# A change to a kernel

A Trainium2 kernel in Tile for eight cores. Each change is traced through the code before it is run; then its result is given, and at the end why.

## The inputs

From the reference program:

~~~python
kernel_name = 'mk_macaron_d1_jaxref_r8_359144'
~~~

The reference program's inputs, by name, type and shape, before any split over the cores:

~~~text
L0_attn_x: bfloat16 [2, 1024, 128]
L0_attn_Wq: bfloat16 [16, 128, 64]
L0_attn_Wk: bfloat16 [16, 128, 64]
L0_attn_Wv: bfloat16 [16, 128, 64]
L0_attn_Wo: bfloat16 [1024, 128]
L0_attn_gamma: bfloat16 [128]
L0_attn_beta: bfloat16 [128]
L0_ffn_shared_w1: bfloat16 [512, 128]
L0_ffn_shared_b1: bfloat16 [512]
L0_ffn_shared_w2: bfloat16 [128, 512]
L0_ffn_shared_b2: bfloat16 [128]
L0_ffn_router_w: bfloat16 [8, 128]
L0_ffn_router_b: bfloat16 [8]
L0_ffn_spec_w1: bfloat16 [8, 512, 128]
L0_ffn_spec_b1: bfloat16 [8, 512]
L0_ffn_spec_w2: bfloat16 [8, 128, 512]
L0_ffn_spec_b2: bfloat16 [8, 128]
~~~

## The kernel

This version passes the check below.

~~~python
from contextlib import ExitStack
from concourse import mybir, bass
F32 = mybir.dt.float32
BF = mybir.dt.bfloat16
U32 = mybir.dt.uint32
AF = mybir.ActivationFunctionType
OP = mybir.AluOpType
ENG = mybir.EngineType
GROUPS = [list(range(8))]
ALL = ("core_a", "core_b", "hbm")
def input_shard_spec():
    return {
        "L0_attn_x": (None, ALL, None),
        "L0_attn_Wq": (ALL, None, None),
        "L0_attn_Wk": (ALL, None, None),
        "L0_attn_Wv": (ALL, None, None),
        "L0_attn_Wo": (ALL, None),
    }
def kernel(tc, ins, outs):
    nc = tc.nc
    PS = bass.MemoryType.PSUM
    with (
        tc.tile_pool(name="const", bufs=1) as cp,
        tc.tile_pool(name="hbuf", bufs=7) as hp,
        tc.tile_pool(name="pbuf", bufs=4) as pp,
        tc.tile_pool(name="ps", bufs=2, space=PS) as ps_s,
        tc.tile_pool(name="pw", bufs=2, space=PS) as ps_w,
        tc.tile_pool(name="po", bufs=2, space=PS) as ps_o,
        tc.manual_schedule(engines={ENG.PE, ENG.Activation, ENG.DVE, ENG.Pool, ENG.SP}),
    ):
        Kernel(nc, tc, ins, outs, cp, hp, pp, ps_s, ps_w, ps_o).run()
class Kernel:
    def __init__(self, nc, tc, ins, outs, cp, hp, pp, ps_s, ps_w, ps_o):
        self.nc, self.tc, self.ins, self.out = nc, tc, ins, outs[0]
        self.cp, self.hp, self.pp, self.ps_s, self.ps_w, self.ps_o = cp, hp, pp, ps_s, ps_w, ps_o
        self.uid = 0
    def T(self, shape, dt, name):
        self.uid += 1
        return self.cp.tile(shape, dt, name=f"{name}_{self.uid}")
    def loads(self):
        nc, ins, T = self.nc, self.ins, self.T
        self.x0 = T([128, 2, 128], BF, "x0")
        nc.sync.dma_start(out=self.x0[:], in_=ins["L0_attn_x"].rearrange("b p d -> p b d"))
        w1_s, w2_s = ins["L0_ffn_shared_w1"], ins["L0_ffn_shared_w2"]
        w1_e, w2_e = ins["L0_ffn_spec_w1"], ins["L0_ffn_spec_w2"]
        self.w1raw, self.w2 = [None] * 9, [None] * 9
        def tr1(lo, hi):
            t = T([128, (hi - lo) * 512], BF, "w1T")
            src = w1_s[:, :] if lo == 0 else w1_e[lo - 1 : hi - 1].rearrange("e f d -> (e f) d")
            nc.sync.dma_start_transpose(out=t[:], in_=src)
            for e in range(lo, hi):
                self.w1raw[e] = t[:, (e - lo) * 512 : (e - lo + 1) * 512]
        def tr2(lo, hi):
            t = T([128, 4, (hi - lo) * 128], BF, "w2T")
            src = w2_s[:, :] if lo == 0 else w2_e[lo - 1 : hi - 1].rearrange("e d f -> (e d) f")
            nc.sync.dma_start_transpose(out=t[:], in_=src)
            for e in range(lo, hi):
                self.w2[e] = t[:, :, (e - lo) * 128 : (e - lo + 1) * 128]
        self.w1p = T([128, 9, 512], BF, "w1p")
        self.rw = T([8, 128], BF, "rw")
        self.rb = T([8, 1], BF, "rb")
        self.zero = T([128, 512], BF, "zero")
        nc.vector.memset(self.zero[:], 0.0)
        self.b2 = T([128, 128], BF, "b2")
        nc.vector.memset(self.b2[:], 0.0)
        nc.scalar.dma_start(out=self.rw[:], in_=ins["L0_ffn_router_w"][:, :])
        nc.scalar.dma_start(out=self.rb[:], in_=ins["L0_ffn_router_b"].rearrange("(e o) -> e o", o=1))
        for lo in (1, 3, 5, 7):
            tr1(lo, lo + 2)
        tr2(1, 5)
        tr1(0, 1)
        tr2(5, 9)
        tr2(0, 1)
        self.wq, self.wk, self.wv = (T([128, 2, 64], BF, n) for n in ("wq", "wk", "wv"))
        self.wo = T([128, 128], BF, "wo")
        nc.sync.dma_start(out=self.wq[:], in_=ins["L0_attn_Wq"].rearrange("h d e -> d h e"))
        nc.sync.dma_start(out=self.wk[:], in_=ins["L0_attn_Wk"].rearrange("h d e -> d h e"))
        nc.sync.dma_start(out=self.wv[:], in_=ins["L0_attn_Wv"].rearrange("h d e -> d h e"))
        nc.sync.dma_start(out=self.wo[:], in_=ins["L0_attn_Wo"][:, :])
        self.gam, self.bet = T([128, 128], BF, "gam"), T([128, 128], BF, "bet")
        nc.sync.dma_start(out=self.gam[:], in_=ins["L0_attn_gamma"].rearrange("(o d) -> o d", o=1).to_broadcast([128, 128]))
        nc.sync.dma_start(out=self.bet[:], in_=ins["L0_attn_beta"].rearrange("(o d) -> o d", o=1).to_broadcast([128, 128]))
    def consts(self):
        nc, ins, T = self.nc, self.ins, self.T
        self.ident = T([128, 128], BF, "ident")
        nc.vector.memset(self.ident[:], 0.0)
        self.amat = T([128, 128], BF, "amat")
        nc.vector.memset(self.amat[:], 0.0)
        self.mhalf = T([128, 2], F32, "mhalf")
        nc.vector.memset(self.mhalf[:], -0.5)
        self.vaug = [T([128, 8, 2, 65], BF, f"vaug{b}") for b in range(2)]
        self.xnb = [T([128, 128], BF, f"xnb{b}") for b in range(2)]
        self.combp = [T([128, 128], BF, f"combp{b}") for b in range(2)]
        for b in range(2):
            nc.vector.memset(self.xnb[b][:, 127:128], 1.0)
            nc.vector.memset(self.combp[b][:], 0.0)
            nc.vector.memset(self.combp[b][:, 8:9], 1.0)
        i = self.ident[:]
        a = self.amat[:]
        nc.gpsimd.affine_select(out=a, in_=a, pattern=[[0, 128]], compare_op=OP.not_equal, fill=-1.0, base=-127, channel_multiplier=1)
        nc.gpsimd.affine_select(out=a, in_=a, pattern=[[-1, 128]], compare_op=OP.not_equal, fill=1.0, base=0, channel_multiplier=1)
        nc.gpsimd.affine_select(out=i, in_=i, pattern=[[-1, 128]], compare_op=OP.not_equal, fill=1.0, base=0, channel_multiplier=1)
        nc.gpsimd.dma_start(out=self.w1p[127:128, 0, :], in_=ins["L0_ffn_shared_b1"].rearrange("(o f) -> o f", o=1))
        nc.gpsimd.dma_start(out=self.w1p[127:128, 1:9, :], in_=ins["L0_ffn_spec_b1"].rearrange("(o e) f -> o e f", o=1))
        self.iota8 = T([128, 2, 2, 8], F32, "iota8")
        nc.gpsimd.iota(self.iota8[:], pattern=[[0, 4], [1, 8]], base=0, channel_multiplier=0, allow_small_or_imprecise_dtypes=True)
        for b in range(2):
            nc.vector.memset(self.vaug[b][:, :, :, 64:65], 1.0)
        warm = T([128, 1], F32, "warm")
        nc.scalar.activation(warm[:], self.mhalf[:, 0:1], AF.Gelu_apprx_tanh)
    def router(self):
        nc, ins, T = self.nc, self.ins, self.T
        rwf, r127 = T([8, 128], F32, "rwf"), T([8, 1], F32, "r127")
        nc.gpsimd.tensor_copy(r127[:], self.rw[:, 127:128])
        nc.gpsimd.tensor_scalar(rwf[:], self.rw[:], r127[:], None, op0=OP.subtract)
        nc.gpsimd.tensor_copy(rwf[:, 127:128], self.rb[:])
        rhl = T([8, 2, 128], BF, "rhl")
        nc.gpsimd.tensor_copy(rhl[:, 0, :], rwf[:])
        nc.gpsimd.tensor_tensor(rhl[:, 1, :], rwf[:], rhl[:, 0, :], op=OP.subtract)
        nc.gpsimd.dma_start(out=self.b2[0:8, :], in_=ins["L0_ffn_spec_b2"][:, :])
        nc.gpsimd.dma_start(out=self.b2[8:9, :], in_=ins["L0_ffn_shared_b2"].rearrange("(o d) -> o d", o=1))
        self.rhl = rhl
    def router_T(self):
        nc, T, rhl = self.nc, self.T, self.rhl
        prt = self.ps_w.tile([128, 2, 8], BF, name="prt", tag="w")
        for k in range(2):
            nc.tensor.transpose(prt[:, k, :], rhl[:, k, :], self.ident[0:8, 0:8])
        self.rT = T([128, 2, 8], BF, "rT")
        nc.vector.tensor_copy(self.rT[:], prt[:])
    def rstd(self, srcs, eps):
        nc, T = self.nc, self.T
        n = len(srcs)
        mv = T([128, n, 2], F32, "mv")
        for i, s in enumerate(srcs):
            st = T([128, 6], F32, "st")
            nc.vector.bn_stats(st[:], s)
            nc.vector.bn_aggr(mv[:, i, :], st[:])
        rs = T([128, n], F32, "rs")
        ve = T([128, n], F32, "ve")
        nc.vector.tensor_scalar_add(ve[:], mv[:, :, 1], eps)
        nc.gpsimd.tensor_tensor(rs[:], ve[:], self.mhalf[:, 0:n], op=OP.pow)
        return [(mv[:, i, 0:1], rs[:, i : i + 1]) for i in range(n)]
    def normal(self, out, src, m):
        self.nc.vector.tensor_scalar(out, src, m[0], m[1], op0=OP.subtract, op1=OP.mult)
    def transposed(self, src, out):
        pt = self.ps_w.tile([128, 128], BF, name="pt", tag="w")
        self.nc.tensor.transpose(pt[:], src, self.ident[:])
        self.nc.vector.tensor_copy(out, pt[:])
    def logits(self, xnT, n):
        nc, T = self.nc, self.T
        pl = self.ps_w.tile([128, n, 8], F32, name="pl", tag="w")
        m8, ix = T([128, n, 8], F32, "m8"), T([128, n, 8], U32, "ix")
        for i in range(n):
            for k in range(2):
                nc.tensor.matmul(pl[:, i, :], lhsT=xnT[i][:], rhs=self.rT[:, k, :], start=(k == 0), stop=(k == 1))
        lg = T([128, n, 8], F32, "lg")
        nc.vector.tensor_copy(lg[:], pl[:])
        for i in range(n):
            nc.vector.max(m8[:, i, :], lg[:, i, :])
            nc.vector.max_index(ix[:, i, :], m8[:, i, :], lg[:, i, :])
        ixf, df = T([128, n, 2], F32, "ixf"), T([128, n], F32, "df")
        nc.vector.tensor_tensor(df[:], m8[:, :, 0], m8[:, :, 1], op=OP.subtract)
        nc.vector.tensor_copy(ixf[:], ix[:, :, 0:2])
        eq = T([128, n, 2, 8], F32, "eq")
        wide = ixf[:].rearrange("p n (k o) -> p n k o", o=1).to_broadcast([128, n, 2, 8])
        nc.vector.tensor_tensor(eq[:], self.iota8[:, 0:n], wide, op=OP.is_equal)
        return df, eq
    def gate_weights(self, df, eq, n, halves, by_exp):
        nc, T = self.nc, self.T
        th, gw = T([128, n], F32, "th"), T([128, n, 2], F32, "gw")
        if by_exp:
            e1 = T([128, n], F32, "e1")
            nc.scalar.activation(th[:], df[:], AF.Exp, scale=-1.0)
            nc.vector.tensor_scalar(e1[:], th[:], 2.0, 2.0, op0=OP.mult, op1=OP.add)
            nc.vector.reciprocal(gw[:, :, 0], e1[:])
            nc.vector.tensor_tensor(gw[:, :, 1], gw[:, :, 0], th[:], op=OP.mult)
        else:
            nc.scalar.activation(th[:], df[:], AF.Tanh, scale=0.5)
            nc.vector.tensor_scalar(gw[:, :, 0], th[:], 0.25, 0.25, op0=OP.mult, op1=OP.add)
            nc.vector.tensor_scalar(gw[:, :, 1], th[:], -0.25, 0.25, op0=OP.mult, op1=OP.add)
        comb = T([128, n, 8], F32, "comb")
        cTs = {}
        wide = gw[:].rearrange("p n (k o) -> p n k o", o=1).to_broadcast([128, n, 2, 8])
        nc.vector.tensor_tensor(eq[:], eq[:], wide, op=OP.mult)
        nc.vector.tensor_tensor(comb[:], eq[:, :, 0, :], eq[:, :, 1, :], op=OP.add)
        for i, b in enumerate(halves):
            nc.gpsimd.tensor_copy(self.combp[b][:, 0:8], comb[:, i, :])
        return {b: comb[:, i, :] for i, b in enumerate(halves)}
    def gate_transposes(self, halves):
        nc = self.nc
        out = {}
        for b in halves:
            cT = self.T([128, 128], BF, "cT")
            self.transposed(self.combp[b][:], cT[:])
            out[b] = cT
        return out
    def warm(self, n):
        if n:
            pz = self.ps_s.tile([128, 512], F32, name="pz", tag="s")
            for _ in range(n):
                self.nc.tensor.matmul(pz[:], lhsT=self.zero[:, 0:128], rhs=self.zero[:], start=True, stop=True)
    def prep(self, e, on_act, tag="w"):
        nc = self.nc
        pw = (self.ps_w if tag == "w" else self.ps_o).tile([128, 512], F32, name="pw", tag=tag)
        nc.tensor.matmul(pw[:], lhsT=self.amat[:], rhs=self.w1raw[e], start=True, stop=True)
        if on_act:
            nc.scalar.copy(self.w1p[0:127, e, :], pw[0:127, :])
        else:
            nc.vector.tensor_copy(self.w1p[0:127, e, :], pw[0:127, :])
    def up(self, es, xnT, n):
        ph = self.ps_s.tile([128, 4 * len(es), n], F32, name="ph", tag="s")
        for k, e in enumerate(es):
            for c in range(4):
                self.nc.tensor.matmul(ph[:, 4 * k + c, :], lhsT=self.w1p[:, e, c * 128 : (c + 1) * 128], rhs=xnT, start=True, stop=True)
        return ph
    def gelu(self, ph, es, n):
        hb = self.hp.tile([128, 4 * len(es), n], BF, name="hb", tag="h")
        self.nc.scalar.activation(hb[:], ph[:], AF.Gelu_apprx_tanh)
        return hb
    def down(self, hb, es, b, cT):
        nc = self.nc
        py = self.ps_o.tile([128, len(es), 128], F32, name="py", tag="o")
        for k, e in enumerate(es):
            for c in range(4):
                nc.tensor.matmul(py[:, k, :], lhsT=hb[:, 4 * k + c, :], rhs=self.w2[e][:, c, :], start=(c == 0), stop=(c == 3 and e > 0))
            if e == 0:
                nc.tensor.matmul(py[:, k, :], lhsT=cT[b][:], rhs=self.b2[:], start=False, stop=True)
        return py
    def add_up(self, py, es, b, comb, src, acc, last):
        for k, e in enumerate(es):
            base = src if e == 1 else acc
            scale = 0.5 if e == 0 else comb[b][:, e - 1 : e]
            self.nc.vector.scalar_tensor_tensor(last if e == 0 else acc, py[:, k, :], scale, base, op0=OP.mult, op1=OP.add)
    def ffn1(self, open_collective):
        T, es = self.T, self.EXPERTS
        src = {b: self.x0[:, b, :] for b in range(2)}
        xnT = [T([128, 128], BF, "xnT1") for _ in range(2)]
        up = lambda b, k: self.up(es[k], xnT[b][:], 128)
        self.warm(8)
        ms = [self.rstd([src[b]], 1e-5)[0] for b in range(2)]
        self.router()
        h, ph = {}, {}
        self.normal(self.xnb[0][:, 0:127], src[0][:, 0:127], ms[0])
        self.transposed(self.xnb[0][:], xnT[0][:])
        self.prep(1, True)
        self.normal(self.xnb[1][:, 0:127], src[1][:, 0:127], ms[1])
        self.prep(2, False, "o")
        self.transposed(self.xnb[1][:], xnT[1][:])
        self.prep(3, True, "o")
        self.prep(4, False)
        ph[0] = up(0, 0)
        h[0, 0] = self.gelu(ph[0], es[0], 128)
        self.prep(5, False, "o")
        ph[1] = up(0, 1)
        h[0, 1] = self.gelu(ph[1], es[1], 128)
        self.prep(6, False)
        self.router_T()
        self.prep(7, True, "o")
        self.prep(8, False, "o")
        de = self.logits(xnT, 2)
        ph[2] = up(0, 2)
        h[0, 2] = self.gelu(ph[2], es[2], 128)
        comb = self.gate_weights(*de, 2, [0, 1], False)
        self.nc.gpsimd.tensor_scalar(self.b2[0:8, :], self.b2[0:8, :], 2.0, None, op0=OP.mult)
        self.cc = open_collective()
        ph[3] = up(0, 3)
        h[0, 3] = self.gelu(ph[3], es[3], 128)
        acc = T([128, 2, 128], F32, "x1")
        self.x1 = {b: acc[:, b, :] for b in range(2)}
        cT, py = {}, {}
        def mm(b, k):
            py[b, k] = self.down(h[b, k], es[k], b, cT)
        def add(b, k):
            self.add_up(py[b, k], es[k], b, comb, src[b], self.x1[b], self.x1[b])
        def up1(b, k):
            h[b, k] = self.gelu(up(b, k), es[k], 128)
        mm(0, 0)
        add(0, 0)
        mm(0, 1)
        add(0, 1)
        self.prep(0, True)
        self.warm(1)
        cT.update(self.gate_transposes([0, 1]))
        up1(0, 4)
        up1(1, 0)
        mm(0, 2)
        add(0, 2)
        up1(1, 1)
        mm(0, 3)
        add(0, 3)
        mm(0, 4)
        add(0, 4)
        up1(1, 2)
        m = self.rstd([self.x1[0]], 1e-5)[0]
        mm(1, 0)
        self.fold_T()
        self.ln2(0, m)
        up1(1, 3)
        mm(1, 1)
        self.ln2_send(0)
        add(1, 0)
        self.fold()
        add(1, 1)
        up1(1, 4)
        self.load_table(AF.Exp)
        for k in (2, 3, 4):
            mm(1, k)
            add(1, k)
        self.warm(2)
    def load_table(self, func):
        self.nc.scalar.activation(self.T([128, 1], F32, "tab")[:], self.mhalf[:, 0:1], func)
    def fold_T(self):
        nc = self.nc
        self.wqT, self.wkT = self.T([128, 2, 128], BF, "wqT"), self.T([128, 128], BF, "wkT")
        nc.gpsimd.memset(self.wqT[:], 0.0)
        pt = self.ps_w.tile([128, 128], BF, name="pt", tag="w")
        nc.tensor.transpose(pt[:], self.wq[:].rearrange("p h e -> p (h e)"), self.ident[:])
        for h in range(2):
            hs = slice(h * 64, (h + 1) * 64)
            nc.vector.tensor_copy(self.wqT[hs, h, :], pt[hs, :])
        self.transposed(self.wk[:].rearrange("p h e -> p (h e)"), self.wkT[:])
    def fold(self):
        nc = self.nc
        pm = self.ps_w.tile([128, 2, 128], F32, name="pm", tag="w")
        for h in range(2):
            nc.tensor.matmul(pm[:, h, :], lhsT=self.wqT[:, h, :], rhs=self.wkT[:], start=True, stop=True)
        self.wm = self.T([128, 2, 128], BF, "wm")
        nc.vector.tensor_copy(self.wm[:], pm[:])
    def ln2(self, b, m):
        self.xn2[b] = self.T([128, 128], BF, "xn2")
        self.normal(self.xn2[b][:], self.x1[b], m)
    def ln2_send(self, b):
        s = self.T([128, 128], BF, "xsend")
        self.transposed(self.xn2[b][:], s[:])
        n = self.cc.remote_dma_broadcast_einops(self.xa[b][:], s[:], remote_sem=self.cc.sems[b], repeat="R p f -> S p R f")
        self.cc.wait_inc(self.cc.sems[b], n, acquire=[self.xa[b][:]])
    def qkv(self, b, half, what, on_act=False):
        nc = self.nc
        xT = self.xa[b][:].rearrange("p r t -> p (r t)")
        sl = slice(half * 512, (half + 1) * 512)
        copy = nc.scalar.copy if on_act else nc.vector.tensor_copy
        if what != "v":
            pq = self.ps_w.tile([128, 4, 128], F32, name="pq", tag="w")
            nc.tensor.matmul(pq[:], lhsT=self.wm[:, what, :], rhs=xT[:, sl], start=True, stop=True)
            copy(self.qm[b][:, half * 4 : half * 4 + 4, what, :], pq[:])
        else:
            pv = self.ps_w.tile([128, 4, 128], F32, name="pv", tag="w")
            for i in range(4):
                t0 = half * 4 + i
                nc.tensor.matmul(pv[:, i, :], lhsT=xT[:, t0 * 128 : (t0 + 1) * 128], rhs=self.wv[:].rearrange("p h e -> p (h e)"), start=True, stop=True)
            copy(self.vaug[b][:, half * 4 : half * 4 + 4, :, 0:64], pv[:].rearrange("p i (h e) -> p i h e", h=2))
    def scores(self, b, u):
        j, t0, t1 = u
        nc = self.nc
        s = self.ps_s.tile([128, 4, 256], F32, name="s", tag="s")
        for i in range(t0, t1):
            nc.tensor.matmul(s[:, i - t0, :], lhsT=self.xa[b][:, i, :], rhs=self.qm[b][:, j].rearrange("p h s -> p (h s)"), start=True, stop=True)
        return s
    def probs(self, u, s):
        j, t0, t1 = u
        nc, n = self.nc, t1 - t0
        p = self.pp.tile([128, n, 2, 128], BF, name="p", tag="P")
        nc.scalar.activation(p[:].rearrange("p n h s -> p n (h s)"), s[:, 0:n, :], AF.Exp, scale=0.125)
        if t1 == j + 1:
            d = p[:, n - 1]
            nc.gpsimd.affine_select(out=d, in_=d, pattern=[[0, 2], [1, 128]], compare_op=OP.is_ge, fill=0.0, base=0, channel_multiplier=-1)
        return p
    def av(self, b, u, p):
        j, t0, t1 = u
        nc = self.nc
        if j % 2 == 0 and t0 == 0:
            self.o = self.ps_o.tile([128, 2, 2, 65], F32, name="o", tag="o")
        for i in range(t0, t1):
            for h in range(2):
                nc.tensor.matmul(self.o[:, j % 2, h, :], lhsT=p[:, i - t0, h, :], rhs=self.vaug[b][:, i, h, :], start=(j % 2 == 0 and h == 0 and i == 0), stop=(j % 2 == 1 and h == 1 and i == j))
    def norm(self, b, m):
        nc, o = self.nc, self.o
        rz = self.T([128, 2, 2], F32, "rz")
        nc.vector.reciprocal(rz[:], o[:, :, :, 64])
        ob = self.T([128, 2, 2, 64], BF, "ob")
        nc.vector.tensor_tensor(ob[:], o[:, :, :, 0:64], rz[:].rearrange("p a (h o) -> p a h o", o=1).to_broadcast([128, 2, 2, 64]), op=OP.mult)
        return ob
    def turn(self, ob):
        nc = self.nc
        pt = self.ps_w.tile([128, 2, 128], BF, name="pto", tag="w")
        for k in range(2):
            nc.tensor.transpose(pt[:, k, :], ob[:, k].rearrange("p h e -> p (h e)"), self.ident[:])
        oT = self.T([128, 2, 128], BF, "oT")
        nc.vector.tensor_copy(oT[:], pt[:])
        return oT
    def project(self, b, m, oT):
        nc = self.nc
        py = self.ps_w.tile([128, 2, 128], F32, name="pyo", tag="w")
        for k in range(2):
            nc.tensor.matmul(py[:, k, :], lhsT=oT[:, k, :], rhs=self.wo[:], start=True, stop=True)
        nc.vector.tensor_copy(self.ysend[b][:, 2 * m : 2 * m + 2, :], py[:])
    def send_y(self, b):
        n = self.cc.remote_dma_broadcast_einops(self.yr[b][:], self.ysend[b][:], remote_sem=self.cc.sems[2 + b], rearrange="R P S F -> S P R F")
        self.cc.wait_inc(self.cc.sems[2 + b], n, acquire=[self.yr[b][:]])
    def attention(self, order, fillers):
        units = []
        for b, j in order:
            units += [(b, (j, 0, j + 1))] if j < 4 else [(b, (j, 0, 4)), (b, (j, 4, j + 1))]
        n = len(units)
        S = {0: self.scores(*units[0])}
        P = {}
        later = []
        for i in range(n + 2):
            if i < n:
                P[i] = self.probs(units[i][1], S[i])
            if i + 1 < n:
                S[i + 1] = self.scores(*units[i + 1])
            for due in [x for x in later if x[0] <= i]:
                due[1]()
                later.remove(due)
            for f in fillers.get(i, []):
                f()
            if i >= 2:
                b, u = units[i - 2]
                self.av(b, u, P[i - 2])
                if u[0] % 2 == 1 and u[2] == u[0] + 1:
                    self.after_pair(b, u[0] // 2, i, later)
        return [f for _, f in later]
    def after_pair(self, b, m, i, later):
        ob = self.norm(b, m)
        cell = {}
        def one():
            cell["oT"] = self.turn(ob)
        def two():
            self.project(b, m, cell["oT"])
        later += [(i + 2, one), (i + 3, two)]
    def ysum(self, b):
        nc = self.nc
        py = self.ps_w.tile([128, 128], F32, name="pys", tag="w")
        for r in range(8):
            nc.tensor.matmul(py[:], lhsT=self.ident[:], rhs=self.yr[b][:, r, :], start=(r == 0), stop=(r == 7))
        y = self.T([128, 128], F32, "y")
        nc.vector.tensor_tensor(y[:], py[:], self.xn2[b][:], op=OP.add)
        return y
    def ln3(self, b, y):
        nc, T = self.nc, self.T
        (m,) = self.rstd([y[:]], 1e-3)
        yn = T([128, 128], F32, "yn")
        nc.vector.scalar_tensor_tensor(yn[:], y[:], m[0], self.gam[:], op0=OP.subtract, op1=OP.mult)
        self.x2[b] = T([128, 128], F32, "x2")
        nc.vector.scalar_tensor_tensor(self.x2[b][:], yn[:], m[1], self.x1b[b][:], op0=OP.mult, op1=OP.add)
    def ln4(self, b):
        (m,) = self.rstd([self.x2[b][:]], 1e-5)
        self.normal(self.xnb[b][:, 0:127], self.x2[b][:, 0:127], m)
    def ln4_T(self, b):
        self.xnT2[b] = self.T([128, 128], BF, "xnT2")
        self.transposed(self.xnb[b][:], self.xnT2[b][:])
    def finish(self, b, osend):
        nc = self.nc
        n = self.cc.remote_dma_broadcast_einops(self.orec[b][:], osend[:], remote_sem=self.cc.sems[4 + b], repeat="R p f -> S p R f")
        self.cc.wait_inc(self.cc.sems[4 + b], n, acquire=[self.orec[b][:]])
        nc.sync.dma_start(out=self.out[b].rearrange("(r p) d -> p r d", p=128), in_=self.orec[b][:])
    def ffn2(self, b, ph, pieces):
        T, es = self.T, self.EXPERTS
        acc, osend = T([128, 128], F32, "x3"), T([128, 128], BF, "osend")
        de = self.logits([self.xnT2[b]], 1)
        hb, cT = {}, {}
        for k in range(5):
            hb[k] = self.gelu(ph[k], es[k], 128)
            if k == 0:
                comb = self.gate_weights(*de, 1, [b], False)
            if k + 2 < 5:
                ph[k + 2] = self.up(es[k + 2], self.xnT2[b][:], 128)
            if k == 2:
                cT = self.gate_transposes([b])
            py = self.down(hb[k], es[k], b, cT)
            for f in pieces.get(k, []):
                f()
            self.add_up(py, es[k], b, comb, self.x2[b][:], acc[:], osend[:])
        return osend
    EXPERTS = ([1, 2], [3, 4], [5, 6], [7, 8], [0])
    def run(self):
        T, tc = self.T, self.tc
        two = lambda shape, dt, name: [T(shape, dt, name + str(b)) for b in range(2)]
        self.xn2, self.x1b, self.x2, self.xnT2, self.x3 = ({} for _ in range(5))
        self.xa, self.yr, self.orec, self.ysend = (two([128, 8, 128], BF, n) for n in ("xa", "yr", "orec", "ysend"))
        self.qm = two([128, 8, 2, 128], BF, "qm")
        self.loads()
        self.consts()
        shared = [t[:] for t in self.xa + self.yr + self.orec]
        with ExitStack() as stack:
            self.ffn1(lambda: stack.enter_context(tc.collective(replica_groups=GROUPS, shared_outs=shared, sems=6)))
            m1 = self.rstd([self.x1[1]], 1e-5)[0]
            for w, act in ((0, True), (1, True), ("v", False)):
                self.qkv(0, 0, w, act)
            Q = lambda b, half, w: (lambda: self.qkv(b, half, w))
            st = {}
            def l2():
                self.ln2(1, m1)
                self.ln2_send(1)
                for b in range(2):
                    self.x1b[b] = T([128, 128], F32, "x1b")
                    self.nc.gpsimd.tensor_tensor(self.x1b[b][:], self.x1[b], self.bet[:], op=OP.add)
            up = lambda b, k: self.up(self.EXPERTS[k], self.xnT2[b][:], 128)
            rest = self.attention(
                [(0, j) for j in range(8)] + [(1, j) for j in (2, 3, 4, 5, 6, 7, 0, 1)],
                {
                    0: [Q(0, 1, 0)],
                    1: [Q(0, 1, 1), l2],
                    2: [Q(0, 1, "v")],
                    6: [Q(1, 0, 0)],
                    7: [Q(1, 0, 1)],
                    8: [Q(1, 0, "v")],
                    10: [Q(1, 1, 0)],
                    11: [Q(1, 1, 1)],
                    14: [Q(1, 1, "v")],
                    16: [lambda: self.send_y(0)],
                    19: [lambda: st.update(y=self.ysum(0)), lambda: self.ln3(0, st["y"])],
                    20: [lambda: self.ln4(0)],
                    22: [lambda: self.ln4_T(0)],
                },
            )
            self.load_table(AF.Gelu_apprx_tanh)
            ph = {0: up(0, 0)}
            rest[0]()
            ph[1] = up(0, 1)
            for f in rest[1:]:
                f()
            self.send_y(1)
            osend = self.ffn2(0, ph, {4: [lambda: st.update(y=self.ysum(1))]})
            self.finish(0, osend)
            self.warm(6)
            self.ln3(1, st["y"])
            self.ln4(1)
            self.ln4_T(1)
            osend = self.ffn2(1, {0: up(1, 0), 1: up(1, 1)}, {})
            self.finish(1, osend)
~~~

## The check

Each version is built for the chip and then run in the instruction-level simulator with its race detector on. The run must end, and the outputs must be finite and agree with the reference within bounds. A version can fail by a data race, a semaphore race, a deadlock, NaN or inf, wrong values, a read of memory that it has not written, or a refusal by the build. The simulator fills memory that was never written with NaN and refuses most reads of bytes that still belong to an earlier tile. Tile gives a tile its slot at its first write; tiles of one tag take their slots in the order in which the code first writes them, while other ready work may be reordered; a deadlock over slots is found when the kernel is built. The race detector takes semaphore waits and drains, with what follows from them, as order. Queue order serves between TensorE's matmuls and transposes, except in the row-tile case below; on another engine it does not order a compute instruction's write after an earlier compute instruction's read, whatever the distance. It also counts as data races, when nothing orders them, two engines on one PSUM bank and 32-partition quadrant, reads included; two matmuls from different row tiles of one tiling mode into one bank and quadrant; and two Pool instructions in which different Q7 cores both read or both write the same 16 partitions, the cores being counted from each operand's start partition. A wait on an engine's compute instruction covers its earlier compute instructions. Most reads of SBUF or PSUM bytes last written under another tensor's name are refused, padding included.

## Change 1, to the kernel above

~~~diff
--- before.py
+++ after.py
@@ -106,6 +106,7 @@
         nc.gpsimd.iota(self.iota8[:], pattern=[[0, 4], [1, 8]], base=0, channel_multiplier=0, allow_small_or_imprecise_dtypes=True)
         for b in range(2):
             nc.vector.memset(self.vaug[b][:, :, :, 64:65], 1.0)
+        nc.vector.memset(self.osend[0][:, 128:130], 0.0)
         warm = T([128, 1], F32, "warm")
         nc.scalar.activation(warm[:], self.mhalf[:, 0:1], AF.Gelu_apprx_tanh)
     def router(self):
@@ -375,10 +376,10 @@
                 nc.tensor.matmul(self.o[:, j % 2, h, :], lhsT=p[:, i - t0, h, :], rhs=self.vaug[b][:, i, h, :], start=(j % 2 == 0 and h == 0 and i == 0), stop=(j % 2 == 1 and h == 1 and i == j))
     def norm(self, b, m):
         nc, o = self.nc, self.o
-        rz = self.T([128, 2, 2], F32, "rz")
-        nc.vector.reciprocal(rz[:], o[:, :, :, 64])
+        rz = self.rz[:, b, m]
+        nc.vector.reciprocal(rz, o[:, :, :, 64])
         ob = self.T([128, 2, 2, 64], BF, "ob")
-        nc.vector.tensor_tensor(ob[:], o[:, :, :, 0:64], rz[:].rearrange("p a (h o) -> p a h o", o=1).to_broadcast([128, 2, 2, 64]), op=OP.mult)
+        nc.vector.tensor_tensor(ob[:], o[:, :, :, 0:64], rz.rearrange("p a (h o) -> p a h o", o=1).to_broadcast([128, 2, 2, 64]), op=OP.mult)
         return ob
     def turn(self, ob):
         nc = self.nc
@@ -450,14 +451,71 @@
     def ln4_T(self, b):
         self.xnT2[b] = self.T([128, 128], BF, "xnT2")
         self.transposed(self.xnb[b][:], self.xnT2[b][:])
-    def finish(self, b, osend):
-        nc = self.nc
+    def in_range(self):
+        nc, T = self.nc, self.T
+        rz = self.rz[:].rearrange("p b m a h -> p (b m a h)")
+        c, e = T([128, 32], F32, "c"), T([128, 32], F32, "e")
+        nc.vector.tensor_scalar(c[:], rz, 1e-20, 1e20, op0=OP.max, op1=OP.min)
+        nc.vector.tensor_tensor(e[:], c[:], rz, op=OP.is_equal)
+        nc.vector.tensor_reduce(self.osend[0][:, 128:129], e[:], axis=mybir.AxisListType.X, op=OP.min)
+    def all_in_range(self):
+        nc, T = self.nc, self.T
+        f = T([128, 1], BF, "f")
+        nc.vector.tensor_reduce(f[:], self.orec[0][:, :, 128], axis=mybir.AxisListType.X, op=OP.min)
+        pf = self.ps_w.tile([1, 1], F32, name="pf", tag="w")
+        nc.tensor.matmul(pf[:], lhsT=f[:], rhs=self.combp[0][:, 8:9], start=True, stop=True)
+        cnt = T([1, 1], mybir.dt.int32, "cnt")
+        nc.vector.tensor_copy(cnt[:], pf[:])
+        return cnt
+    def guarded_attention(self, b, amask):
+        nc, T = self.nc, self.T
+        for j in range(8):
+            if j % 2 == 0:
+                self.o = self.ps_o.tile([128, 2, 2, 65], F32, name="o", tag="o")
+            for h in range(2):
+                s = self.ps_s.tile([128, 8, 128], F32, name="s", tag="s")
+                for i in range(0, j + 1, 4):
+                    k = min(i + 4, j + 1)
+                    nc.tensor.matmul(s[:, i:k, :], lhsT=self.qm[b][:, j, h, :], rhs=self.xa[b][:, i:k, :], start=True, stop=True)
+                nc.vector.tensor_tensor(s[:, j, :], s[:, j, :], amask[:], op=OP.add)
+                m = self.hp.tile([128, 2], F32, name="m", tag="m")
+                nc.vector.tensor_reduce(m[:, 0:1], s[:, 0 : j + 1, :], axis=mybir.AxisListType.XY, op=OP.max)
+                nc.vector.tensor_scalar(m[:, 1:2], m[:, 0:1], -0.125, None, op0=OP.mult)
+                p = self.pp.tile([128, 8, 128], BF, name="pg", tag="P")
+                nc.scalar.activation(p[:, 0 : j + 1, :], s[:, 0 : j + 1, :], AF.Exp, scale=0.125, bias=m[:, 1:2])
+                pt = self.ps_w.tile([128, 8, 128], BF, name="ptg", tag="w")
+                for i in range(j + 1):
+                    nc.tensor.transpose(pt[:, i, :], p[:, i, :], self.ident[:])
+                pT = self.pp.tile([128, 8, 128], BF, name="pTg", tag="P")
+                nc.vector.tensor_copy(pT[:, 0 : j + 1, :], pt[:, 0 : j + 1, :])
+                for i in range(j + 1):
+                    nc.tensor.matmul(self.o[:, j % 2, h, :], lhsT=pT[:, i, :], rhs=self.vaug[b][:, i, h, :], start=(j % 2 == 0 and h == 0 and i == 0), stop=(j % 2 == 1 and h == 1 and i == j))
+            if j % 2 == 1:
+                self.project(b, j // 2, self.turn(self.norm(b, j // 2)))
+    def again(self, shared):
+        nc, tc = self.nc, self.tc
+        amask = self.T([128, 128], F32, "amask")
+        nc.gpsimd.memset(amask[:], 0.0)
+        nc.gpsimd.affine_select(out=amask[:], in_=amask[:], pattern=[[-1, 128]], compare_op=OP.is_ge, fill=-3e38, base=0, channel_multiplier=1)
+        for b in range(2):
+            self.guarded_attention(b, amask)
+        with tc.collective(replica_groups=GROUPS, shared_outs=shared, sems=6) as self.cc:
+            for b in range(2):
+                self.send_y(b)
+            for b in range(2):
+                self.ln3(b, self.ysum(b))
+                self.ln4(b)
+                self.ln4_T(b)
+                self.ffn2(b, {k: self.up(self.EXPERTS[k], self.xnT2[b][:], 128) for k in range(2)}, {})
+                self.finish(b)
+    def finish(self, b):
+        nc, osend = self.nc, self.osend[b]
         n = self.cc.remote_dma_broadcast_einops(self.orec[b][:], osend[:], remote_sem=self.cc.sems[4 + b], repeat="R p f -> S p R f")
         self.cc.wait_inc(self.cc.sems[4 + b], n, acquire=[self.orec[b][:]])
-        nc.sync.dma_start(out=self.out[b].rearrange("(r p) d -> p r d", p=128), in_=self.orec[b][:])
+        nc.sync.dma_start(out=self.out[b].rearrange("(r p) d -> p r d", p=128), in_=self.orec[b][:, :, 0:128])
     def ffn2(self, b, ph, pieces):
         T, es = self.T, self.EXPERTS
-        acc, osend = T([128, 128], F32, "x3"), T([128, 128], BF, "osend")
+        acc, osend = T([128, 128], F32, "x3"), self.osend[b]
         de = self.logits([self.xnT2[b]], 1)
         hb, cT = {}, {}
         for k in range(5):
@@ -471,15 +529,17 @@
             py = self.down(hb[k], es[k], b, cT)
             for f in pieces.get(k, []):
                 f()
-            self.add_up(py, es[k], b, comb, self.x2[b][:], acc[:], osend[:])
-        return osend
+            self.add_up(py, es[k], b, comb, self.x2[b][:], acc[:], osend[:, 0:128])
     EXPERTS = ([1, 2], [3, 4], [5, 6], [7, 8], [0])
     def run(self):
         T, tc = self.T, self.tc
         two = lambda shape, dt, name: [T(shape, dt, name + str(b)) for b in range(2)]
         self.xn2, self.x1b, self.x2, self.xnT2, self.x3 = ({} for _ in range(5))
         self.xa, self.yr, self.orec, self.ysend = (two([128, 8, 128], BF, n) for n in ("xa", "yr", "orec", "ysend"))
+        self.orec[0] = T([128, 8, 130], BF, "orec0")
         self.qm = two([128, 8, 2, 128], BF, "qm")
+        self.rz = T([128, 2, 4, 2, 2], F32, "rz")
+        self.osend = [T([128, 130], BF, "osend0"), T([128, 128], BF, "osend1")]
         self.loads()
         self.consts()
         shared = [t[:] for t in self.xa + self.yr + self.orec]
@@ -522,11 +582,14 @@
             for f in rest[1:]:
                 f()
             self.send_y(1)
-            osend = self.ffn2(0, ph, {4: [lambda: st.update(y=self.ysum(1))]})
-            self.finish(0, osend)
+            self.ffn2(0, ph, {2: [self.in_range], 4: [lambda: st.update(y=self.ysum(1))]})
+            self.finish(0)
             self.warm(6)
             self.ln3(1, st["y"])
             self.ln4(1)
             self.ln4_T(1)
-            osend = self.ffn2(1, {0: up(1, 0), 1: up(1, 1)}, {})
-            self.finish(1, osend)
+            self.ffn2(1, {0: up(1, 0), 1: up(1, 1)}, {3: [lambda: st.update(n=self.all_in_range())]})
+            self.finish(1)
+        n = self.nc.values_load(st["n"][0:1, 0:1], min_val=0, max_val=128)
+        with tc.If(n < 128):
+            self.again(shared)
~~~

### Trace

1. The hunks in order.
   - `consts`: a DVE memset of `osend[0][:, 128:130]`.
   - `norm`: `rz` becomes the slice `self.rz[:, b, m]`.
   - New `in_range` and `all_in_range`: DVE reductions, one matmul into a `[1, 1]` tile of tag "w", and an int32 copy.
   - New `guarded_attention` and `again`: tags "s", "o", "w", "P", a new tag "m" in `hp`, and a second collective with six semaphores.
   - `finish` and `ffn2`: `osend` is kept per half, and the output reads `orec[b][:, :, 0:128]`.
   - `run`: `orec[0]` becomes `[128, 8, 130]`, with new `self.rz` and `self.osend`, two new pieces, and `values_load` with `tc.If(n < 128)` after the first collective.

2. Is `self.osend` there when `consts` touches it? `self.osend = [...]` stands before `self.loads()` and `self.consts()`, so the Python name exists. The memset writes columns 128 and 129, 4 bytes in bf16. Later `in_range` rewrites column 128 and `add_up` with `last=osend[:, 0:128]` writes the rest at e == 0. All 130 columns are written under this name before `finish(0)` sends `osend[:]`; column 129 has only the memset.

3. Are the slices of `rz` complete before `in_range` reads all 32? The shape is [128, 2, 4, 2, 2], so `self.rz[:, b, m]` is [128, 2, 2], matching `o[:, :, :, 64]`. First trip: b = 0, j = 1 gives m = 0. Middle: b = 0, j = 7 gives m = 3. The order for b = 1 is 2,3,4,5,6,7,0,1, which gives m = 1, 2, 3, 0. That is eight writes of four values, 32 in all. `after_pair` calls `norm` at once and defers only `turn` and `project`, so the last `norm` is traced at i = n + 1 of `attention`, before `ffn2(0, ...)`. Every element is written.

4. What value does the flag take? `c` clamps rz to [1e-20, 1e20] and `is_equal` gives 1.0 where nothing was clamped. Each denominator includes the diagonal key, masked scores contribute 0, and up to 1024 unshifted exponentials of normalised inputs stay far inside 1e±20. The min is 1.0, exact in bf16. Both reductions are min, so nothing accumulates in low precision, although their outputs are bf16. A builder check that refused any bf16 reduction output would stop here; no printed line shows one.

5. Does the payload fit its destination? `osend[0]` is [128, 130] and `orec[0]` [128, 8, 130], so "R p f -> S p R f" puts rank R at byte offset R·260: 0 first, 780 for rank 3, 1820 for rank 7, ending at 2080. Each is a multiple of 4. For b = 1 the row is still 256 bytes. `shared` is built after `self.orec[0]` is replaced, so it names the new tile. The old `orec0` tile is never accessed, so never needs a slot. The output DMA takes 128 of 130 columns, the right rows for `out`.

6. Can `all_in_range` read `orec[0]` too early? It is called at k = 3 of `ffn2(1, ...)`, after `finish(0)`, whose `wait_inc(self.cc.sems[4 + b], n, acquire=[self.orec[b][:]])` acquires the whole tile. The DVE read of [128, 8] with step 130 depends on that acquire, as the output DMA does. Cross-core cycle? Each core sends half 0 before this point, and that send needs nothing from half 1's finish. No cycle.

7. Is the count matmul legal? lhsT `f` is [128, 1], rhs `combp[0][:, 8:9]` is [128, 1] holding 1.0 from `consts`; `gate_weights` rewrites only columns 0:8. The output is one fp32 in a "w" bank, with start and stop set, giving 128. VectorE reads PSUM and writes int32 to SBUF, which the Trainium skill allows. The two-slot tag "w" gets `pf` after the gate transpose, whose copy frees its slot; k = 4 needs no further "w" tile.

8. Is the loaded value uniform? Every core reads all eight ranks' flags, so every core gets the same n. With n = 128, `n < 128` is false everywhere, and no core enters the second collective alone. The load follows the ExitStack and depends on `cnt`, a tracked write.

9. The branch must still build. `s` is [128, 8, 128] fp32 = 4096 bytes, two banks, the same as the old `[128, 4, 256]`. Totals are 4 + 2 + 2 = 8 banks. Matmuls over i:k cover at most 4·128 = 512 columns: j = 0 gives 128, j = 4 gives 512 and 128, j = 7 gives 512 twice. Each stays within a bank, as the PSUM page of the Trainium skill demands. `ptg` is 8·128·2 = 2048 bytes, one bank. `pg` and `pTg` are 2048 bytes, equal to the earlier maximum of tag "P".

10. Operand legality there: the mask add has one PSUM input and one SBUF input, with an fp32 PSUM output. The XY reduce gives [128, 1]. Exp takes an fp32 [128, 1] bias. GpSimd touches only `amask` in SBUF. All operands start at partition 0.

11. Slot cycles in the branch? Per (j, h), `s` is freed after Exp, `pg` after the transposes, `pTg` after the AV matmuls, `m` after Exp. At j odd, `turn` and `project` use "w" in sequence. Before `ffn2`, two `up` tiles fill both "s" slots; gelu of k = 0 frees one before `up` of k = 2. `ysum` precedes them. No cycle over slots appears.

12. Reuse of buffers by the second collective: `guarded_attention` reads `xa` before that collective is entered; `yr` and `orec` are passed as `shared_outs`, so readiness is signalled again. Whether a collective inside `tc.If` is accepted under `manual_schedule` is not in any printed line; the verdict cannot rest on it.

13. Weighing. No certain fault was met. The riskiest new access is the DVE read of column 128 of `orec[0]`, closed by `wait_inc` with `acquire=[self.orec[b][:]]`; the residual risk is a build refusal over the conditional collective. The forecast is that the version passes with the branch untaken.

Verdict before the run: it passes the check (chance of passing: 70 in 100).

### Result

The version passed the check.

## Why change 1 passed

A near version read memory that it had not written, or went out of bounds:

~~~text
concourse.bass_interp.WorkerFailure: Worker process crashed during simulation: 1 (exit code 1), 2 (exit code 1), 3 (exit code 1), 5 (exit code 1)
Worker 1 raised RuntimeError: Attempt to read data for sbuf tensor osend0_13_126 (id: 17) accessed memory that's partially uninitialized
(The other workers' errors are in this exception's `raised`, and on stderr.)
~~~

From that version to this one:

~~~diff
--- before.py
+++ after.py
@@ -107,4 +107,5 @@
         for b in range(2):
             nc.vector.memset(self.vaug[b][:, :, :, 64:65], 1.0)
+        nc.vector.memset(self.osend[0][:, 128:130], 0.0)
         warm = T([128, 1], F32, "warm")
         nc.scalar.activation(warm[:], self.mhalf[:, 0:1], AF.Gelu_apprx_tanh)
~~~

The easiest place to break is the widened send tile. `T([128, 130], BF, "osend0")` is sent whole by `remote_dma_broadcast_einops(self.orec[b][:], osend[:], ...)`, so all 130 columns are read. `add_up` writes `osend[:, 0:128]` and `in_range` writes `self.osend[0][:, 128:129]`. Column 129 has one writer, `nc.vector.memset(self.osend[0][:, 128:130], 0.0)`, which runs in `consts`, long before `finish(0)`.

The near version differs only by that memset. Its message names `osend0_13_126` and "partially uninitialized": 129 columns written, one never. The message names no instruction, but the broadcast in `finish` is the only line that reads `osend[0]`, and it reads the whole tile. The rule comes from the check and the message: in most reads, this send's included, every byte read must have been written, padding included. The original kernel had a 128-column `osend`, fully written by `add_up`, with no padding.

No printed line reads received column 129: the output takes `[:, :, 0:128]` and the count takes column 128. On a chip the missing memset would therefore likely send only unread garbage (not run). The flag's path holds because `acquire=[self.orec[b][:]]` orders the later DVE read of column 128 after the announced count.

The trace in hindsight. Step 2 decided it: all 130 columns of `osend[0]` are written before `finish(0)`, and column 129 "has only the memset". Step 13 ranks the `orec[0]` read as riskiest instead; the near run shows that column 129 was a real edge.

Step 10 is false for the branch: "GpSimd touches only `amask` in SBUF". `again` also calls `rstd` through `ln3` and `ln4`, whose `pow` runs on Pool, and `gate_weights`, whose copy into `combp` does too.

Step 4's score range and step 12's "readiness is signalled again" rested on unprinted inputs and builder behaviour. The pass settles that the build accepts the conditional collective and the bf16 reductions. It does not show whether the branch ran.

To carry over. When a send tile is widened to carry a flag and padding, match every column that the whole-tile send reads to a writer under that name; in a `repeat=` broadcast from SBUF like this one, a pad column that no receiver uses still needs one to pass this check.
